# A change to a kernel

A Trainium2 kernel in Tile for eight cores. Each change is traced through the code before it is run; then its result is given, and at the end why.

## The inputs

From the reference program:

~~~python
kernel_name = 'mk_cond_resid_d1_seqx_r4_8652c8'
_drawn_inputs = setup_float32
def setup_float32(seed: int=0):
    np.random.seed(seed)
    _w = jnp.asarray
    def _rec_inputs():
        import jax
        import jax.numpy as jnp
        _rk = jax.random.key(0)
        x = 0.0001044 + 1 * jax.random.normal(jax.random.fold_in(_rk, 1), (32, 256, 256), jnp.float32)
        _lenS = 256 - jax.random.randint(jax.random.fold_in(_rk, 7), (32,), 0, max(1, 256 // 4) + 1, jnp.int32)
        _lenS2 = 256 - jax.random.randint(jax.random.fold_in(_rk, 8), (32,), 0, max(1, 256 // 4) + 1, jnp.int32)
        cond_1024 = 0.00141218 + 0.997886 * jax.random.normal(jax.random.fold_in(_rk, 11), (32, 256), jnp.float32)
        return (x, cond_1024)
    x, cond_1024 = _rec_inputs()
    def _L0_cond_setup():
        import jax, jax.numpy as jnp
        import numpy as np
        B, T, C = (64, 128, 256)
        key = jax.random.key(0)
        ks = jax.random.split(key, 17)
        s_in = 1.0 / np.sqrt(C)
        def lin(kw, kb, fan_in):
            s = 1.0 / np.sqrt(fan_in)
            W = jax.random.uniform(kw, (C, fan_in), jnp.float32, -s, s)
            b = jax.random.uniform(kb, (C,), jnp.float32, -s, s)
            return (W, b)
        Wxz, bxz = lin(ks[0], ks[1], C)
        Whz, bhz = lin(ks[2], ks[3], C)
        Wxr, bxr = lin(ks[4], ks[5], C)
        Whr, bhr = lin(ks[6], ks[7], C)
        Wxh, bxh = lin(ks[8], ks[9], C)
        Whh, bhh = lin(ks[10], ks[11], C)
        Whq, bhq = lin(ks[12], ks[13], C)
        X = jax.random.normal(ks[14], (B, T, C), jnp.float32)
        h0 = jax.random.normal(ks[15], (B, C), jnp.float32)
        return {'X': X, 'h0': h0, 'Wxz': Wxz, 'bxz': bxz, 'Whz': Whz, 'bhz': bhz, 'Wxr': Wxr, 'bxr': bxr, 'Whr': Whr, 'bhr': bhr, 'Wxh': Wxh, 'bxh': bxh, 'Whh': Whh, 'bhh': bhh, 'Whq': Whq, 'bhq': bhq}
    _L0_cond_all = _L0_cond_setup()
    _L0_cond_in = {k: v for k, v in _L0_cond_all.items() if k in ('Wxz', 'bxz', 'Whz', 'bhz', 'Wxr', 'bxr', 'Whr', 'bhr', 'Wxh', 'bxh', 'Whh', 'bhh', 'Whq', 'bhq')}
    del _L0_cond_all
    return {'x': x, 'cond_1024': cond_1024, 'L0_cond_Wxz': _L0_cond_in['Wxz'], 'L0_cond_bxz': _L0_cond_in['bxz'], 'L0_cond_Whz': _L0_cond_in['Whz'], 'L0_cond_bhz': _L0_cond_in['bhz'], 'L0_cond_Wxr': _L0_cond_in['Wxr'], 'L0_cond_bxr': _L0_cond_in['bxr'], 'L0_cond_Whr': _L0_cond_in['Whr'], 'L0_cond_bhr': _L0_cond_in['bhr'], 'L0_cond_Wxh': _L0_cond_in['Wxh'], 'L0_cond_bxh': _L0_cond_in['bxh'], 'L0_cond_Whh': _L0_cond_in['Whh'], 'L0_cond_bhh': _L0_cond_in['bhh'], 'L0_cond_Whq': _L0_cond_in['Whq'], 'L0_cond_bhq': _L0_cond_in['bhq']}
def setup_float32(seed=0):
    import zlib
    import numpy as np
    out = dict(_drawn_inputs(seed))
    spreads = {}
    factors = {'L0_cond_bxz': 21.65,
     'L0_cond_Whz': 3.845,
     'L0_cond_bhz': 23.279,
     'L0_cond_Wxr': 8.0,
     'L0_cond_bxr': 64.0,
     'L0_cond_Whr': 40.972,
     'L0_cond_bhr': 64.0,
     'L0_cond_bxh': 3.155,
     'L0_cond_bhh': 3.53}
    for name, (base, spread) in spreads.items():
        noise = np.random.default_rng([zlib.crc32(name.encode()), seed]).standard_normal(out[name].shape)
        drawn = base * np.exp(spread * noise) if base else spread * noise
        out[name] = jnp.asarray(drawn.astype(out[name].dtype))
    for name, factor in factors.items():
        out[name] = (out[name] * factor).astype(out[name].dtype)
    return out
def setup_inputs():
    return {k: jnp.asarray(v).astype(jnp.bfloat16) for k, v in setup_float32(0).items()}
~~~

## The kernel

This version passes the check below.

~~~python
import contextlib
import numpy as np
from concourse import mybir
K_ITERS = 7
NB = 4
T = 256
TP = 258
P = 128
CORES = ("core_a", "core_b", "hbm")
LEAD = 1
def input_shard_spec():
    return {"x": (CORES, None, None), "cond_1024": (CORES, None)}
def kernel(tc, ins, outs):
    nc = tc.nc
    bf16, f32 = mybir.dt.bfloat16, mybir.dt.float32
    AF, ALU = mybir.ActivationFunctionType, mybir.AluOpType
    x, cond, out = ins["x"], ins["cond_1024"], outs[0]
    w = {g: ins["L0_cond_W" + g] for g in ("xz", "xr", "xh", "hz", "hr", "hh", "hq")}
    bias = {g: ins["L0_cond_b" + g] for g in ("xz", "hz", "xr", "hr", "xh", "hh", "hq")}
    with contextlib.ExitStack() as ctx:
        const = ctx.enter_context(tc.sbuf_pool(name="const", bufs=1))
        work = ctx.enter_context(tc.sbuf_pool(name="work", bufs=4))
        zpool = ctx.enter_context(tc.psum_pool(name="zpool", bufs=1))
        ppool = ctx.enter_context(tc.psum_pool(name="ppool", bufs=4))
        ident = const.tile([P, P], bf16, name="ident")
        ones = const.tile([2, T], bf16, name="ones")
        warm = const.tile([P, 1], f32, name="warm")
        nc.vector.memset(warm[:], 0.0)
        nc.scalar.activation(warm[:], warm[:], AF.Sigmoid)
        nc.vector.memset(ones[:], 1.0)
        brh = const.tile([4, T], bf16, name="brh")
        bz = const.tile([2, T], bf16, name="bz")
        cond_sb = const.tile([NB, T], bf16, name="cond_sb")
        bq_sb = const.tile([P, T], bf16, name="bq_sb")
        ident_d = nc.inline_tensor(np.eye(P, dtype=np.float32), name="ident_f32")
        nc.gpsimd.dma_start(out=ident[:], in_=ident_d[:, :])
        for i, g in enumerate(("xr", "hr", "xh", "hh")):
            nc.gpsimd.dma_start(out=brh[i : i + 1, :], in_=bias[g][None, :])
        for i, g in enumerate(("xz", "hz")):
            nc.gpsimd.dma_start(out=bz[i : i + 1, :], in_=bias[g][None, :])
        x_sb = const.tile([P, NB, 2, T], bf16, name="x_sb")
        wn = {g: const.tile([P, 2, T], bf16, name="wn_" + g) for g in w}
        def load_x(b):
            nc.sync.dma_start(out=x_sb[:, b], in_=x[b].rearrange("(j p) c -> p j c", p=P))
        def load_w(g, eng):
            eng.dma_start(out=wn[g][:], in_=w[g].rearrange("(o p) c -> p o c", p=P))
        load_x(0)
        load_w("xr", nc.scalar)
        load_w("xh", nc.sync)
        load_w("xz", nc.scalar)
        nc.sync.dma_start(out=cond_sb[:], in_=cond[:, :])
        load_w("hr", nc.scalar)
        load_x(1)
        load_w("hz", nc.scalar)
        load_x(2)
        load_w("hh", nc.scalar)
        load_x(3)
        load_w("hq", nc.scalar)
        nc.gpsimd.dma_start(out=bq_sb[:], in_=bias["hq"][None, :].to_broadcast([P, T]))
        wT = {g: const.tile([P, 2, T], bf16, name="wT_" + g) for g in w}
        xT = [const.tile([P, 2, T], bf16, name=f"xT{b}") for b in range(NB)]
        bT = const.tile([P, 2, 2], f32, name="bT")
        Zt = [const.tile([P, 2, TP], f32, name=f"Zt{b}") for b in range(NB)]
        bt = [const.tile([P, 2, TP], f32, name=f"bt{b}") for b in range(NB)]
        Hb = [[const.tile([P, 2, TP], bf16, name=f"H{b}_{i}") for i in range(2)] for b in range(NB)]
        pz = [zpool.tile([P, 2, T], f32, name=f"pz{b}") for b in range(NB)]
        xb = const.tile([P, NB, 2, T], f32, name="xb")
        mine = [const.tile([P, 2 * T], bf16, name=f"mine{b}") for b in range(NB)]
        every = [const.tile([P, 8, 2 * T], bf16, name=f"every{b}") for b in range(NB)]
        xg = {}
        def bank(dt=f32, shape=(P, 2, T)):
            return ppool.tile(list(shape), dt, name="bank")
        def transpose4(dst, src, eng):
            ps = bank(bf16)
            for o in range(2):
                for k in range(2):
                    nc.tensor.transpose(ps[:, k, o * P : (o + 1) * P], src[:, o, k * P : (k + 1) * P], ident[:])
            if eng is nc.scalar:
                nc.scalar.copy(dst[:], ps[:])
            else:
                nc.vector.tensor_copy(dst[:], ps[:])
        def setup():
            for b in range(NB):
                nc.gpsimd.memset(Zt[b][:, :, 0 : TP : TP - 1], 0.0)
                nc.gpsimd.memset(bt[b][:, :, TP - 1 : TP], 0.0)
            pb = bank(bf16, (P, 2, 8))
            for k in range(2):
                nc.tensor.transpose(pb[:, k, 0:4], brh[:, k * P : (k + 1) * P], ident[0:4, 0:4])
            btmp = const.tile([P, 2, 4], f32, name="btmp")
            nc.vector.tensor_copy(btmp[:], pb[:, :, 0:4])
            nc.vector.tensor_add(bT[:], btmp[:, :, 0:4:2], btmp[:, :, 1:4:2])
        def setup_h0():
            pc = bank(bf16, (P, 2, 8))
            for k in range(2):
                nc.tensor.transpose(pc[:, k, 0:NB], cond_sb[:, k * P : (k + 1) * P], ident[0:NB, 0:NB])
            for b in range(NB):
                nc.vector.tensor_copy(bt[b][:, :, 0:1], pc[:, :, b : b + 1])
        def xproj(b):
            for gi, g in ((0, "r"), (1, "h")):
                ps = bank()
                for o in range(2):
                    for k in range(2):
                        nc.tensor.matmul(ps[:, o, :], wT["x" + g][:, k, o * P : (o + 1) * P], xT[b][:, k, :],
                                         start=(k == 0), stop=(k == 1))
                xg[g, b] = const.tile([P, 2, T], bf16, name=f"xg_{g}{b}")
                for o in range(2):
                    if g == "r":
                        nc.vector.tensor_scalar_add(xg[g, b][:, o, :], ps[:, o, :], bT[:, o, gi : gi + 1])
                    else:
                        nc.scalar.activation(xg[g, b][:, o, :], ps[:, o, :], AF.Identity, bias=bT[:, o, gi : gi + 1])
            for o in range(2):
                sl = slice(o * P, (o + 1) * P)
                for k in range(2):
                    nc.tensor.matmul(pz[b][:, o, :], wT["xz"][:, k, sl], xT[b][:, k, :],
                                     start=(o == 0 and k == 0), stop=False, skip_group_check=True)
                nc.tensor.matmul(pz[b][:, o, :], bz[:, sl], ones[:], start=False, stop=True, skip_group_check=True)
        def update(b, k, hsrc):
            zc = work.tile([P, 2, T], f32, name="zc")
            nc.scalar.activation(Zt[b][:, :, 1 : T + 1], pz[b][:], AF.Sigmoid)
            nc.scalar.activation(zc[:], pz[b][:], AF.Sigmoid, scale=-1.0)
            ht = work.tile([P, 2, T], f32, name="ht")
            nc.scalar.activation(ht[:], hsrc[:], AF.Tanh)
            nc.gpsimd.tensor_mul(bt[b][:, :, 1 : T + 1], zc[:], ht[:])
            nc.vector.tensor_tensor_scan(Hb[b][k % 2][:].rearrange("p a t -> p (a t)"),
                                         Zt[b][:].rearrange("p a t -> p (a t)"),
                                         bt[b][:].rearrange("p a t -> p (a t)"),
                                         0.0, ALU.mult, ALU.add)
        def mm(ps, g, b, rhs):
            for o in range(2):
                nc.tensor.matmul(ps[:, o, :], ident[:], xg[g, b][:, o, :], start=True, stop=False)
                for k in range(2):
                    nc.tensor.matmul(ps[:, o, :], wT["h" + g][:, k, o * P : (o + 1) * P], rhs[:, k, :],
                                     start=False, stop=(k == 1))
        def iterate(b, k):
            Hp = Hb[b][(k - 1) % 2][:, :, 0:T]
            pr = bank()
            mm(pr, "r", b, Hp)
            R = work.tile([P, 2, T], bf16, name="R")
            nc.scalar.activation(R[:], pr[:], AF.Sigmoid)
            RH = work.tile([P, 2, T], bf16, name="RH")
            nc.vector.tensor_mul(RH[:], R[:], Hp)
            if k == 1:
                D = Hp
            else:
                Dt = work.tile([P, 2, T], bf16, name="D")
                nc.vector.tensor_sub(Dt[:], Hp, Hb[b][k % 2][:, :, 0:T])
                D = Dt[:]
            for o in range(2):
                for kk in range(2):
                    nc.tensor.matmul(pz[b][:, o, :], wT["hz"][:, kk, o * P : (o + 1) * P], D[:, kk, :],
                                     start=False, stop=(kk == 1), skip_group_check=True)
            ph = bank()
            mm(ph, "h", b, RH)
            update(b, k, ph)
        def finish(b):
            H = Hb[b][K_ITERS % 2]
            py = bank()
            for j in range(2):
                for k in range(2):
                    nc.tensor.matmul(py[:, j, :], H[:, k, 1 + j * P : 1 + (j + 1) * P], wT["hq"][:, k, :],
                                     start=(k == 0), stop=(k == 1))
            nc.vector.tensor_add(mine[b][:].rearrange("p (j c) -> p j c", j=2), py[:], xb[:, b])
            with tc.collective(replica_groups=[list(range(8))], shared_outs=[every[b][:]], sems=1) as cc:
                (recv,) = cc.sems
                cc.remote_dma_broadcast_einops(every[b][:], mine[b][:], remote_sem=recv, repeat="R p f -> S p R f")
                cc.wait_inc(recv, 16, acquire=[every[b][:]])
            for j in range(2):
                eng = nc.sync if j == 0 else nc.scalar
                eng.dma_start(out=out[b : 32 : NB, j * P : (j + 1) * P, :].rearrange("r p c -> p r c"),
                              in_=every[b][:, :, j * T : (j + 1) * T])
        def prep(bs, ws):
            for b in bs:
                transpose4(xT[b], x_sb[:, b], nc.vector)
            for i, g in enumerate(ws):
                transpose4(wT[g], wn[g], nc.scalar if i % 2 == 0 else nc.vector)
        setup()
        prep((0,), ("xr", "xh", "xz"))
        setup_h0()
        xproj(0)
        update(0, 0, xg["h", 0])
        prep((1,), ("hr", "hz", "hh"))
        xproj(1)
        update(1, 0, xg["h", 1])
        groups = ((0, 1), (2, 3))
        for s in range(1, K_ITERS + 1 + LEAD):
            if s <= K_ITERS:
                for b in groups[0]:
                    iterate(b, s)
            if s == 1:
                for b in groups[1]:
                    prep((b,), ())
                    xproj(b)
                    update(b, 0, xg["h", b])
            if s == 3:
                prep((), ("hq",))
                for b in range(NB):
                    for j in range(2):
                        nc.gpsimd.tensor_add(xb[:, b, j], x_sb[:, b, j], bq_sb[:])
            if s - LEAD >= 1:
                for b in groups[1]:
                    iterate(b, s - LEAD)
            if s == K_ITERS:
                for b in groups[0]:
                    finish(b)
        for b in groups[1]:
            finish(b)
~~~

## The check

Each version is built for the chip and then run in the instruction-level simulator with its race detector on. The run must end, and the outputs must be finite and agree with the reference within bounds. A version can fail by a data race, a semaphore race, a deadlock, NaN or inf, wrong values, a read of memory that it has not written, or a refusal by the build. The simulator fills memory that was never written with NaN and refuses most reads of bytes that still belong to an earlier tile. Tile gives a tile its slot at its first write; tiles of one tag take their slots in the order in which the code first writes them, while other ready work may be reordered; a deadlock over slots is found when the kernel is built.

## Change 1, to the kernel above

~~~diff
--- before.py
+++ after.py
@@ -1,6 +1,7 @@
 import contextlib
 import numpy as np
 from concourse import mybir
+from concourse.libnrt import CoreAddress, get_dma_mask_from_physical, logical_to_physical_core_id
 K_ITERS = 7
 NB = 4
 T = 256
@@ -66,8 +67,9 @@
         pz = [zpool.tile([P, 2, T], f32, name=f"pz{b}") for b in range(NB)]
         xb = const.tile([P, NB, 2, T], f32, name="xb")
         mine = [const.tile([P, 2 * T], bf16, name=f"mine{b}") for b in range(NB)]
-        every = [const.tile([P, 8, 2 * T], bf16, name=f"every{b}") for b in range(NB)]
+        every = [const.tile([P, 7, 2 * T], bf16, name=f"every{b}") for b in range(NB)]
         xg = {}
+        cc = ctx.enter_context(tc.collective(replica_groups=[list(range(8))], shared_outs=[e[:] for e in every], sems=NB))
         def bank(dt=f32, shape=(P, 2, T)):
             return ppool.tile(list(shape), dt, name="bank")
         def transpose4(dst, src, eng):
@@ -160,13 +162,23 @@
                     nc.tensor.matmul(py[:, j, :], H[:, k, 1 + j * P : 1 + (j + 1) * P], wT["hq"][:, k, :],
                                      start=(k == 0), stop=(k == 1))
             nc.vector.tensor_add(mine[b][:].rearrange("p (j c) -> p j c", j=2), py[:], xb[:, b])
-            with tc.collective(replica_groups=[list(range(8))], shared_outs=[every[b][:]], sems=1) as cc:
-                (recv,) = cc.sems
-                cc.remote_dma_broadcast_einops(every[b][:], mine[b][:], remote_sem=recv, repeat="R p f -> S p R f")
-                cc.wait_inc(recv, 16, acquire=[every[b][:]])
+            recv = cc.sems[b]
+            for arm in tc.SwitchCoreId([mybir.EngineType.Pool]):
+                rank = arm.logical % 8
+                base = arm.logical - rank
+                phys = [logical_to_physical_core_id(base + r, arm.node_id_4) for r in range(8)]
+                masks = [get_dma_mask_from_physical(phys[r], phys[0]) for r in range(8)]
+                if rank:
+                    cc.remote_dma(every[b][:, rank - 1, :], mine[b][:], remote_sem=recv,
+                                  pid=CoreAddress.from_physical(phys[0]).pnc, routing_id=arm.pa.rid,
+                                  dma_engine_mask=masks[rank])
+                else:
+                    cc.wait_entry_barrier(synchronizes=[every[b][:]])
+                    cc.wait_inc(recv, sum(m.bit_count() for m in masks[1:]), acquire=[every[b][:]])
             for j in range(2):
                 eng = nc.sync if j == 0 else nc.scalar
-                eng.dma_start(out=out[b : 32 : NB, j * P : (j + 1) * P, :].rearrange("r p c -> p r c"),
+                eng.dma_start(out=out[b, j * P : (j + 1) * P, :], in_=mine[b][:, j * T : (j + 1) * T])
+                eng.dma_start(out=out[b + NB : 32 : NB, j * P : (j + 1) * P, :].rearrange("r p c -> p r c"),
                               in_=every[b][:, :, j * T : (j + 1) * T])
         def prep(bs, ws):
             for b in bs:
~~~

### Trace

1. Hunks in order.
 a. Import of `CoreAddress`, `get_dma_mask_from_physical`, `logical_to_physical_core_id`.
 b. `every[b]` shrinks from `[P, 8, 512]` to `[P, 7, 512]` bf16, four tiles in `const`.
 c. One collective `cc` with `sems=NB` is entered on `ctx`, with all four `every` tiles as `shared_outs`. It replaces four collectives of one semaphore each.
 d. In `finish`, the broadcast and `wait_inc(recv, 16, ...)` give way to a Pool `SwitchCoreId`. Ranks 1 to 7 send `mine[b]` to rank 0, and rank 0 waits.
 e. The output DMAs: `mine[b]` goes to row `b`, and `every[b]` goes to rows `b+4, b+8, ..., b+28`.

2. Space. Each `every` tile falls from 8192 to 7168 bytes per partition, so four tiles give back 4096 bytes. PSUM is not touched: `zpool` holds four 2 KiB tiles and `ppool` four 2 KiB slots, eight banks as before. No space fault follows.

3. Life of the collective. Does `cc` outlive the tiles it shares? It is entered on `ctx` after the four pools, and an ExitStack closes in reverse, so `cc` closes before `const` is released. The tiles have one buffer each under distinct names, so no slot is reused under a remote write. This closes on the order of the `enter_context` calls.

4. Semaphore per trip. `recv = cc.sems[b]` gives index 0 for b=0, 1 for b=1, 2 for b=2 and 3 for b=3. `finish` runs for 0 and 1 at s=7 and for 2 and 3 after the loop. Each semaphore therefore serves one buffer and one wait. The Trainium skill's DMA page warns that two transfers sharing a semaphore can satisfy each other's wait. Here seven senders share one, but the wait asks for the total of them all, so no partial set can meet it.

5. The count. Does rank 0 wait for the number that arrives? Sender r passes `dma_engine_mask=masks[rank]`, and rank 0 waits for `sum(m.bit_count() for m in masks[1:])`. Both sides compute `masks[r]` from the pair `(phys[r], phys[0])`. If each masked engine posts one increment, as the DMA page describes for participating engines, the sum matches. The old total was 16 for eight sources, which is two per source; two masked engines per source would make this one 14. The inside of `get_dma_mask_from_physical` is not printed, so the value of each mask stays open, but no disagreement is visible.

6. Entry order. Can a sender write before rank 0 is ready? The `else` arm calls `cc.wait_entry_barrier(synchronizes=[every[b][:]])`, while the sender arm has only `remote_dma`. The earlier broadcast had no visible barrier call either, so a sending call may carry its own wait; those lines are left out. On rank 0 nothing local writes or reads `every[b]` before the wait, so an early arrival would overwrite no local access. No local conflict is found here.

7. Shapes of the transfer. `every[b][:, rank - 1, :]` is `[128, 512]` and `mine[b][:]` is `[128, 512]`, both bf16 in SBUF. Rank 1 lands in slot 0, rank 4 in slot 3, rank 7 in slot 6. Slots 0 to 6 all exist, and no two senders share one.

8. Producer of `mine[b]`. The `nc.vector.tensor_add(mine[b]...)` writes all 512 columns from `py` and `xb`. The remote send and the new local DMA both read it afterwards, and tile dependencies cover both reads. Nothing rewrites `mine[b]`, since each b has its own tile.

9. Rows on rank 0. Its shard holds global rows 0 to 3, so local b is row `b`, written from `mine[b]`. `out[b + NB : 32 : NB]` for b=0 is 4, 8, ..., 28, seven rows; for b=3 it is 7, 11, ..., 31, seven rows. Rank r's batch b is global row 4r+b and sits in slot r-1, which matches. With j=0 columns 0 to 255 of the tile go to output positions 0 to 127, and with j=1 columns 256 to 511 go to 128 to 255. Rank 0's output is complete and correct, with the read of `every[b]` placed after the acquire.

10. The same lines on ranks 1 to 7. The two `eng.dma_start` calls stand outside the `for arm` block and under no rank test, so every core issues them. Who writes `every[b]` on rank 3? Every `remote_dma` carries `pid=CoreAddress.from_physical(phys[0]).pnc`, so all seven senders target rank 0. The old broadcast, which filled `every[b]` on all eight cores, is gone. No memset or other local write of `every[b]` exists in `setup`, `prep` or elsewhere.

11. Following step 10 for b=0, j=0 on rank 3: `nc.sync` reads `every[0][:, :, 0:256]`, 7 × 256 elements on 128 partitions, none of them ever written on that core. The simulator holds NaN there. If the read is let through, the DMA carries those values into rows 4, 8, ..., 28 of that core's `out`. The same occurs for j=1 on `nc.scalar` and for b=1, 2 and 3. Ranks 1 to 7 have no wait on `recv` either, although a wait would not help, since no data is sent to them.

12. The remaining row on those ranks. `out[b]` on rank 3 receives that rank's batch b, which is global row 12+b, so row `b` is finite but belongs elsewhere. Whether the comparison takes every core's `out` or only rank 0's is not printed. The code before the change completed the whole output on all eight cores.

13. Weighing. Rank 0's gather, semaphore indices and row map hold together as printed. On seven cores the output DMA reads a tile no instruction writes there, on every schedule, at the first `finish`. That read comes before any comparison; if it is let through, NaN would show in those cores' outputs. The change survives only if the check ignores both the read and the other cores' outputs. The forecast is a failure by the read of never-written memory, with NaN in an output as the close alternative.

Verdict before the run: it reads memory that it has not written, or goes out of bounds (chance of passing: 36 in 100).

### Result

The version read memory that it had not written, or went out of bounds.

~~~text
concourse.bass_interp.WorkerFailure: Worker process crashed during simulation: 5 (exit code 1), 7 (exit code 1)
Worker 5 raised RuntimeError: Attempt to read data for sbuf tensor every0_181 (id: 54) accessed memory that's uninitialized
(The other workers' errors are in this exception's `raised`, and on stderr.)
~~~

## Trying a fix

Steps 10 and 11 found it: workers 5 and 7 crashed, and worker 5's `every0_181` is `every0`, the `b=0` tile that only rank 0 receives. The output copies need the rank test. Rank 0's arm supplies it and keeps the gather; the misplaced row `b` store moves too.

~~~diff
--- before.py
+++ after.py
@@ -176,9 +176,8 @@
                     cc.wait_entry_barrier(synchronizes=[every[b][:]])
                     cc.wait_inc(recv, sum(m.bit_count() for m in masks[1:]), acquire=[every[b][:]])
-            for j in range(2):
-                eng = nc.sync if j == 0 else nc.scalar
-                eng.dma_start(out=out[b, j * P : (j + 1) * P, :], in_=mine[b][:, j * T : (j + 1) * T])
-                eng.dma_start(out=out[b + NB : 32 : NB, j * P : (j + 1) * P, :].rearrange("r p c -> p r c"),
-                              in_=every[b][:, :, j * T : (j + 1) * T])
+                    for j in range(2):
+                        nc.gpsimd.dma_start(out=out[b, j * P : (j + 1) * P, :], in_=mine[b][:, j * T : (j + 1) * T])
+                        nc.gpsimd.dma_start(out=out[b + NB : 32 : NB, j * P : (j + 1) * P, :].rearrange("r p c -> p r c"),
+                                            in_=every[b][:, :, j * T : (j + 1) * T])
         def prep(bs, ws):
             for b in bs:
~~~

Only rank 0 now reads `every[b]`, after its announced count, so no core reads an unwritten tile. The copies issue from Pool because the switch covers Pool alone. Tile sizes and counts stay the same. The main risk is that the check compares every core's `out`, which ranks 1 to 7 no longer write. The first fault may also have hidden a wrong mask count or an unordered remote increment. Rank 0 alone probably suffices, with a large doubt. Chance of passing: 60 in 100.

The patched version passed the check.

The run confirms that the output copies are sound when only rank 0 issues them; the patched version was not run on a chip. The patch cures the fault and keeps the gather. It gives up issuing the copies from `nc.sync` and `nc.scalar`: all now share Pool with the `tensor_mul` of later updates. Moving the `mine[b]` copy was not tested alone. Ranks 1 to 7 now write no row of `out`.

## Why change 1 failed

The rule comes from the check: a `dma_start` read of SBUF bytes never written is refused. A transfer puts data into a receive buffer only on the cores that it reaches, so each `dma_start` that reads the buffer outside the arms needs a writer on its own core. Before the change the broadcast supplied one, filling `every[b]` on all eight cores ahead of the copies.

A chip has no such check: the unpatched copy would likely move stale bytes to rows of `out` on ranks 1 to 7.

The trace in hindsight. The forecast was right, and steps 10 and 11 decided it. Step 11 is false in "Ranks 1 to 7 have no wait on `recv` either": a dependent after the join waits for the largest count over the arms, with the other arms padded up to it. Its next clause holds, as no data arrives there. Steps 5 and 6 rested on left-out lines. The patched version settles step 5 for the simulator: rank 0's copies wait for the mask sum, and the run ends with correct values. It also makes step 12's doubt likely settled, towards outputs of ranks 1 to 7 not being compared, since those cores write none of `out`.

To carry over. When a broadcast to all cores becomes a gather to one, list every later read of the receive buffer that still runs on all cores, and name its writer on a core that receives nothing.
